# A change to a kernel

A Trainium2 kernel in raw Bass. Each change is traced through the code before it is run; then its result is given, and at the end why.

## The inputs

From the reference program:

~~~python
kernel_name = 'mk_gnn_ffn_d2_gnn_r16_70a71f'
~~~

The reference program's inputs, by name, type and shape:

~~~text
x: float32 [6250, 256]
src: int32 [100000]
dst: int32 [100000]
edge_attr_64: float32 [100000, 64]
L0_gnn_u: float32 [64, 128]
L0_gnn_W1: float32 [448, 512]
L0_gnn_b1: float32 [512]
L0_gnn_W2: float32 [512, 256]
L0_gnn_b2: float32 [256]
L0_ffn_Wr: float32 [256, 8]
L0_ffn_br: float32 [8]
L0_ffn_W1: float32 [8, 256, 512]
L0_ffn_b1: float32 [8, 512]
L0_ffn_W2: float32 [8, 512, 256]
L0_ffn_b2: float32 [8, 256]
L0_ffn_gamma: float32 [256]
L0_ffn_beta: float32 [256]
L1_gnn_W: float32 [256, 256]
L1_ffn_gate_w: float32 [256, 8]
L1_ffn_gate_b: float32 [8]
L1_ffn_w1: float32 [8, 256, 1024]
L1_ffn_b1: float32 [8, 1024]
L1_ffn_w2: float32 [8, 1024, 256]
L1_ffn_b2: float32 [8, 256]
~~~

## The kernel

This version passes the check below. Parts that the changes do not touch are left out, as marked.

~~~python
import concourse.bass as bass
from concourse import mybir
from contextlib import ExitStack
NODES, EDGES, D, DE, DG = 6250, 100000, 256, 64, 128
P = 125
T, ET = NODES // P, EDGES // P
GT = 2
G, N = T // GT, GT * P
EB = 10
B = ET // EB
K = 5
HID0, HID1, HID2 = 512, 512, 1024
E, CAP = 8, 977
SLOTS = 1000
ST = SLOTS // P
HB = B // 2
CB = (4, 12, 8, 8, 8, 20, 12, 8)
CFIRST = tuple(sum(CB[:c]) for c in range(len(CB)))
CLAST = tuple(CFIRST[c] + CB[c] - 1 for c in range(len(CB)))
GA = 14
BR = 128
TB = -(-NODES // BR)
CG = tuple(-(-((EB * P * n + TB * (BR - 1)) // BR) // GA) for n in CB)
GFIRST = tuple(sum(CG[:c]) for c in range(len(CB)))
NGA = sum(CG)
CW = DE + 1
RW = CW + 2
PB = 7
ND = 5
DB = CFIRST[ND]
CAPS = (2, 3, 2, 2, 2)
RANGES = ((288, (0, 1), 0), (352, (2,), 0), (464, (3,), 0), (304, (4,), 0), (304, (4,), 304))
SPAN = (288, 288, 352, 464, 608)
FIRST_OF = (0, 0, 2, 3, 4)
NK = 48
KD = GA * sum(CG[:ND]) + max(CAPS)
STEP_TILES = tuple(sum(CAPS[c] for c in chunks) for _, chunks, _ in RANGES)
# ... lines 38 to 45 stand in the diff
HB0 = 2 * DB
NHB = 2 * B - HB0
NB = NODES + 128
FIRST_OF_RANGE = tuple(min(r for r in range(len(RANGES)) if c in RANGES[r][1]) for c in range(ND))
MADD = tuple((r, c) for r in range(len(RANGES)) for c in RANGES[r][1])
WP = GA // 2
NV = 4
NS = 4
FAR = 65536.0
ROOT_AT = 20
XH_AT = 30
A2_AT = 42
WEIGHTS_AT = 28
ZHALF = 7
CT = ET // G
ZSEM = (0, 1, 2, 2, 3, 3, 4, 4)
HW = EB // 2
MEAN, RSTD, PROB = range(D, D + 3)
XW = D + 3
EPS = 1e-5
FMAX = 3.4028234663852886e38
class Steps:
    def __init__(self, sem=None):
        self.sem, self.base, self.k = sem, 0, 0
    def up(self):
        self.k += 1
        return 1
    def value(self):
        return self.base + self.k
def in_turns(eng, steps, body, total, head, tail, unit, first=0):
    per = 0
    for g in range(first, first + head):
        had = steps.value()
        body(g)
        per = steps.value() - had
    start = steps.value()
    with eng.Fori((first + head) // unit, (total - tail) // unit) as i:
        for s in range(unit):
            g = i * unit + s
            steps.base, steps.k = start + (g - first - head) * per, 0
            body(g, s)
            assert steps.k == per
    steps.base, steps.k = start + (total - tail - first - head) * per, 0
    for g in range(total - tail, total):
        body(g)
def turns(eng, r, turn):
    turn(r, 0)
    with eng.Fori(1, 3) as i:
        turn(r, i)
    turn(r, 3)
def uses(g, s, each):
    return g * (each // 2) + (each - s * (each // 2))
def build(nc, a, out):
    f32, f32r, bf16, i32, u32 = mybir.dt.float32, mybir.dt.float32r, mybir.dt.bfloat16, mybir.dt.int32, mybir.dt.uint32
    ALU, ACT, AX = mybir.AluOpType, mybir.ActivationFunctionType, mybir.AxisListType.X
    ctx = ExitStack()
    with ctx:
        def sb(name, shape, dt=f32):
            return ctx.enter_context(nc.sbuf_tensor(name, shape, dt))
        def sem(name):
            return ctx.enter_context(nc.semaphore(name))
        place = {}
        def area(name, shape):
            place[name] = -(-nc.sbuf_base // 32) * 32
            return sb(name, shape)
        def dram(name, rows, cols):
            return nc.dram_tensor(name, (rows, cols), f32, kind="Internal").ap()
        sorted_rows = [dram(f"sorted{c}", CG[c] * GA * BR, RW) for c in range(len(CB))]
        node_sum = [dram(f"node_sum{k}", NODES + P, D) for k in range(K)]
        hid_x = nc.dram_tensor("hid_x", (G, 128, 4 * N), f32, kind="Internal").ap()
        h_rows = dram("h_rows", NODES, D)
        h_parts = dram("h_parts", TB * BR, 2 * D)
        ends_kept = dram("ends_kept", P, 3 * ET)
        tab_kept = dram("tab_kept", BR, 2 * ND * TB + ND)
        sorted_ends = nc.dram_tensor("sorted_ends", (BR, 2, KS), f32, kind="Internal").ap()
        x3_rows = dram("x3_rows", NODES, XW)
        x_area = area("x", [128, T * D])
        x = x_area[0:P, :].rearrange("p (t d) -> p t d", t=T)
        big = area("big", [128, T * D])
        mid = area("mid", [128, 10240])
# ... lines 126 to 142 left out
        before = sb("before", [P, P])
# ... lines 144 to 198 left out
        S, o = cut(big, P, o, 2 * EB * P)
# ... lines 200 to 202 left out
        S = S.rearrange("p (s t q) -> p s t q", s=2, t=EB)
# ... lines 204 to 223 left out
        btab = big[:, 11200:11200 + 2 * ND * TB + ND]
        first_words = big[0:1, 11700:11700 + ND * TB].bitcast(i32)
# ... lines 226 to 246 left out
        keep, o = cut(mid, BR, 3200, 2 * GA * NK)
        keep = keep.rearrange("p (c t) -> p c t", c=2)
# ... lines 249 to 286 left out
        for _, c in MADD:
            m_, o = cut(mid, BR, o, TB * CAPS[c])
# ... lines 289 to 302 left out
        tab_in = ends[:, 2800:2800 + 2 * ND * TB + ND]
# ... lines 304 to 336 left out
        dst_in = [a["dst"][CFIRST[c] * EB * P:(CLAST[c] + 1) * EB * P].rearrange("(p i) -> p i", p=P) for c in range(ND)]
# ... lines 338 to 344 left out
        s_raw, s_x, s_wA, s_cst, s_wB, s_b2r = sem("raw_ends_in"), sem("x_in"), sem("wA_in"), sem("small_in"), sem("wB_in"), sem("b2rows_in")
# ... lines 346 to 352 left out
        s_keep, s_kset = sem("sorted_ends_copied"), sem("sorted_ends_placed")
# ... lines 354 to 377 left out
        s_mt = [sem(f"msg_scattered{k}") for k in range(K)]
        s_v3, s_r3, s_x3, s_t3, s_t3e, s_l3, s_l3e = sem("ln3_var"), sem("ln3_rstd"), sem("ln3_rows"), sem("ln3_T_in_psum"), sem("ln3_T_in_sbuf"), sem("gate_in_psum"), sem("gate_in_sbuf")
        s_gate, s_grk = sem("gate_args_probs_onehot_slots"), sem("gate_ranks_then_tokens_in_psum")
        s_rows, s_prob = [sem(f"x3_rows_written{i}") for i in range(2)], sem("probabilities_written")
        s_hot, s_from = sem("slot_onehots_set"), sem("slot_indices_set")
        s_xe, s_wE = [sem(f"slot_rows_in{i}") for i in range(2)], [sem(f"wE_in{i}") for i in range(2)]
        s_t5, s_t5hi, s_t5lo = sem("slots_T_in_psum"), sem("slots_T_hi"), sem("slots_T_lo")
        s_whi, s_wlo, s_h5, s_h5e, s_hhi, s_hlo = sem("wE_hi"), sem("wE_lo"), sem("ffn1_hidden_in_psum"), sem("ffn1_hidden_in_sbuf"), sem("ffn1_hidden_hi"), sem("ffn1_hidden_lo")
        s_o5, s_o5e = sem("ffn1_out_in_psum"), sem("ffn1_out_read")
        s_xn, s_y5, s_base, s_sc = sem("slot_rows_normalised"), sem("results_set"), sem("x3_written"), [sem(f"results_scattered{i}") for i in range(2)]
        s_dsel2, DSEL2 = s_aT, G
        s_adj, ADJ = s_t0, G
        s_adje, ADJE = s_t0e, G
        s_prod, PROD = s_aTe, G
        s_hin, HIN = [s_hxin[0], s_hxin[1], s_hxw], [16 * ((G + 1) // 2), 16 * (G // 2), 16 * G]
        s_radd, RADD = s_x0, G
        s_accT, ACCT = s_cmm, G
        s_upd, UPD = s_h0, 4 * G
        s_hplo, HPLO = s_h1, 2 * G
        s_endk, ENDK = s_raw, 32
        s_tabs, TABS = s_t1, G
        QN = E * ST // GT
        QE = ST // GT
        HALF = (2, 3, 6, 7)
        HALF0 = (2, 3, 6, 1)
        def chunk_of(b):
            return max(c for c in range(len(CB)) if CFIRST[c] <= b)
        def of_expert(e, es, j):
            return (e, es, j) if j < QE else (e + 1, 1 - es, j - QE)
        def weight_piece(k, w1_, w2_):
            return w1_[:, k, :] if k < 2 else w2_[:, 4 * (k - 2):4 * (k - 1), :]
        block = ctx.enter_context(nc.Block())
        @block.sync
        def _(sp):
            steps = Steps()
            def load_ends(c):
                sp.dma_start(src_i[:, CFIRST[c] * EB:(CLAST[c] + 1) * EB], src_in[c]).then_inc(s_src[min(c, 1)], 16)
                if c < ND:
                    sp.dma_start(dst_i[:, CFIRST[c] * EB:(CLAST[c] + 1) * EB], dst_in[c]).then_inc(s_src[min(c, 1)], 16)
            def load_block(b):
                c, k = chunk_of(b), b % NV
                if b >= NV:
                    sp.wait_ge(s_put[k], 16 * EB * (b // NV))
                i = (b - CFIRST[c]) * EB
                sp.dma_start(va[k][:, :, 0:DE], attr[c][:, i:i + EB, :]).then_inc(s_va[k], 16)
            def zero_region(c, j):
                sp.dma_start(sorted_z[c][:, j * GA * RW:(j + 1) * GA * RW], z[:, 0:GA * RW]).then_inc(s_zreg[ZSEM[c]], 16)
            def load_hidden(g, s=None):
                s = g % 2 if s is None else s
                if not (isinstance(g, int) and g < 2):
                    sp.wait_ge(s_h1e, g * 2 - 2)
                sp.dma_start(hx[:, s], hid_x[bass.ds(g, 1)].rearrange("a p (m n) -> p (a m) n", m=4)).then_inc(s_hxin[s], 16)
            load_ends(0)
            load_block(0)
            for c in range(1, len(CB)):
                load_ends(c)
            sp.wait_ge(s_zreg[0], 16 * CG[0])
            for b in range(1, NV):
                load_block(b)
            for j in range(ZHALF):
                zero_region(1, j)
            sp.dma_start(raw_i[:, 0], a["src"].rearrange("(c t p) -> t c p", c=8, p=P)).then_inc(s_raw, 16)
            sp.dma_start(raw_i[:, 1], a["dst"].rearrange("(c t p) -> t c p", c=8, p=P)).then_inc(s_raw, 16)
            sp.dma_start(h_parts[NODES:TB * BR, :], z[0:TB * BR - NODES, 0:2 * D]).then_inc(s_kept, 16)
            regions = [(c, j) for c in range(2, len(CB)) for j in range(CG[c])]
            for b in range(NV, B):
                load_block(b)
                for _ in range(1 + b % 2):
                    if regions:
                        zero_region(*regions.pop(0))
                if b == WEIGHTS_AT:
                    sp.wait_ge(s_rawT, 1)
                    w1 = a["L0_gnn_W1"]
                    sp.dma_start(wA1x, w1[0:D, :].rearrange("(c p) f -> p c f", p=128)).then_inc(s_wA, 16)
                    sp.dma_start(wU, w1[D + DE:D + DE + DG, :]).then_inc(s_wA, 16)
                    sp.dma_start(wA1e, w1[D:D + DE, :]).then_inc(s_wA, 16)
                    sp.dma_start(wA2, a["L0_gnn_W2"].rearrange("(c p) d -> p c d", p=128)).then_inc(s_wA, 16)
            sp.wait_ge(s_hxw, 16 * G)
            load_hidden(0)
            load_hidden(1)
            sp.wait_ge(s_sched, 1)
            sp.dma_start(ends_kept, ends[0:P, 0:KEPT]).then_inc(s_kept, 16)
            sp.dma_start(tab_kept, btab).then_inc(s_kept, 16)
            sp.wait_ge(s_kset, ND * len(KEEP_PARTS))
            sp.dma_start(sorted_ends, kept).then_inc(s_endk, 16)
            in_turns(sp, steps, load_hidden, G, 0, 3, 2, first=2)
            sp.wait_ge(s_kept, 48)
            sp.wait_ge(s_endk, ENDK + 16)
            sp.wait_ge(s_router, 2)
            for k in range(2):
                e = sp.value_load(rt_id[0:1, k:k + 1], min_val=0, max_val=E - 1)
                sp.dma_start(wB1[:, :, k * HID1:(k + 1) * HID1],
                             a["L0_ffn_W1"][bass.ds(e, 1)].rearrange("a (c p) f -> p (a c) f", p=128)).then_inc(s_wB, 16)
                sp.dma_start(wB2[:, 4 * k:4 * k + 4, :],
                             a["L0_ffn_W2"][bass.ds(e, 1)].rearrange("a (c p) d -> p (a c) d", p=128)).then_inc(s_wB, 16)
                with nc.allow_non_contiguous_dma(reason="a bias as a column"):
                    sp.dma_start(bB1[:, 4 * k:4 * k + 4],
                                 a["L0_ffn_b1"][bass.ds(e, 1)].rearrange("a (c p) -> p (a c)", p=128)).then_inc(s_wB, 16)
                sp.dma_start(b2rows[:, k, :], a["L0_ffn_b2"][bass.ds(e, 1)]).then_inc(s_b2r, 16)
            def store_h(g, s=None):
                if isinstance(g, int) and g == G - 2:
                    sp.wait_ge(s_oB, G)
                    sp.dma_start(ends[0:P, 0:KEPT], ends_kept).then_inc(s_back, 16)
                sp.wait_ge(s_hplo, HPLO + g + 1)
                sp.dma_start(h_v[:, bass.ds(g * GT, GT), :], h_row).then_inc(s_hw[0], 16)
                sp.dma_start(hp_v[:, bass.ds(g * GT, GT), :], h_part_r[:, :, :, :].bitcast(f32).rearrange("p t k d -> p t (k d)")).then_inc(s_hw[1], 16)
            in_turns(sp, steps, store_h, G, 2, 3, 2)
            sp.dma_start(tab_in, tab_kept).then_inc(s_back, 16)
            sp.dma_start(kept_dst, sorted_ends[:, 1, :]).then_inc(s_back, 16)
            sp.dma_start(kept_lo, sorted_ends[:, 0, :]).then_inc(s_back, 16)
            for k in range(2):
                sp.wait_ge(s_hw[k], 16 * G)
            def load_h(r, h, q, i, slot):
                if not (isinstance(i, int) and q + 12 * i < 3):
                    sp.wait_ge(s_prod, PROD + q + 12 * i - 2)
                sp.dma_start(h_in_r[:, slot].bitcast(f32).rearrange("p k d -> p (k d)"), h_parts.rearrange("(b p) d -> b p d", p=BR)[bass.ds(h, 1)].rearrange("a p d -> p (a d)")).then_inc(s_hin[slot], 16)
            def h_turn(r, i):
                for k in range(12):
                    q = r * TB + k + 1
                    load_h(r, i * 12 + k + 1, q, i, q % 3)
            def load_parts():
                for r in range(len(RANGES)):
                    load_h(r, 0, r * TB, 0, r * TB % 3)
                    turns(sp, r, h_turn)
            def load_dst(b, s=None):
                s = b % 2 if s is None else s
                if isinstance(b, int) and b < 2:
                    sp.wait_ge(s_t2, G)
                else:
                    sp.wait_ge(s_dsel, b - 1)
                sp.dma_start(rowb[:, s], a["dst"][bass.ds(b * (EB * P), EB * P)].partition_broadcast(P)
                             .rearrange("p (t q) -> p t q", t=EB)).then_inc(s_drow[s], 16)
            def load_tables(g, s=None):
                s = g % 2 if s is None else s
                if not (isinstance(g, int) and g < 2):
                    sp.wait_ge(s_fs, g - 1)
                for k in range(K):
                    sp.dma_start(tab[:, s, k], ns_v[k][:, bass.ds(g * GT, GT), :]).then_inc(s_drow[s], 16)
            with sp.If_eq(sp.to_reg(sp.value_load(in_order[0:1, 0:1], min_val=0, max_val=1)), 1):
                load_parts()
            with sp.Else():
                sp.wait_ge(s_branch, 1)
                in_turns(sp, steps, load_dst, B, 2, 2, 2)
                for k in range(K):
                    sp.wait_ge(s_mt[k], 16 * EB // K * B)
                in_turns(sp, steps, load_tables, G, 2, 3, 2)
            def store_x3(g, s=None):
                s = g % 2 if s is None else s
                n = bass.ds(g * GT, GT)
                sp.wait_ge(s_upd, UPD + g + 1)
                sp.dma_start(x3_v[:, n, 0:D], x[:, n, :]).then_inc(s_rows[s], 16)
                sp.dma_start(out_v[:, n, :], x[:, n, :]).then_inc(s_base, 16)
            in_turns(sp, steps, store_x3, G, 2, 3, 2)
            sp.wait_ge(s_gate, 2)
            with nc.allow_non_contiguous_dma(reason="three columns of the experts' rows"):
                sp.dma_start(x3_v[:, :, D:XW], row3).then_inc(s_prob, 16)
            def load_expert(e, s=None):
                s = e % 2 if s is None else s
                if isinstance(e, int) and e < 2:
                    if e == 0:
                        sp.wait_ge(s_gate, 4)
                else:
                    sp.wait_ge(s_y5, (e - 1) * QE)
                sp.dma_start(w1E[:, s], a["L1_ffn_w1"][bass.ds(e, 1)].rearrange("a (c p) f -> p (a c) f", p=128)).then_inc(s_wE[s], 16)
                sp.dma_start(w2E[:, s], a["L1_ffn_w2"][bass.ds(e, 1)].rearrange("a (c p) d -> p (a c) d", p=128)).then_inc(s_wE[s], 16)
                with nc.allow_non_contiguous_dma(reason="a bias as a column"):
                    sp.dma_start(b1E[:, s], a["L1_ffn_b1"][bass.ds(e, 1)].rearrange("a (c p) -> p (a c)", p=128)).then_inc(s_wE[s], 16)
# ... lines 545 to 549 left out
        @block.scalar
        def _(act):
            steps = Steps()
            act.wait_ge(s_start, 1)
            act.wait_ge(s_va[0], 16)
            for j in range(CG[0]):
                act.dma_start(sorted_z[0][:, j * GA * RW:(j + 1) * GA * RW], z[:, 0:GA * RW]).then_inc(s_zreg[ZSEM[0]], 16)
            def low_column(b):
                c, k, n = chunk_of(b), b % NV, slice(b * EB, (b + 1) * EB)
                if b == CFIRST[c]:
                    act.wait_ge(s_pos, c + 1)
                if b >= NV:
                    act.wait_ge(s_put[k], 16 * EB * (b // NV))
                act.activation(va[k][:, :, CW:CW + 1], src_lo[:, n].unsqueeze(2), ACT.Copy)
                if b < DB:
                    act.activation(va[k][:, :, CW + 1:RW], dst_p[:, n].unsqueeze(2), ACT.Copy)
                act.activation(to_row[k], pos[:, n], ACT.Copy).then_inc(s_col, 1)
            for b in range(NV):
                low_column(b)
            for j in range(ZHALF, CG[1]):
                act.dma_start(sorted_z[1][:, j * GA * RW:(j + 1) * GA * RW], z[:, 0:GA * RW]).then_inc(s_zreg[ZSEM[1]], 16)
            def row(name):
                return a[name].partition_broadcast(P)
            with nc.allow_non_contiguous_dma(reason="biases and u[0] as columns"):
                act.dma_start(b1A[:, :], a["L0_gnn_b1"].rearrange("(c p) -> p c", p=128)).then_inc(s_cst, 16)
                act.dma_start(u0[:, :], a["L0_gnn_u"][0:1, :].rearrange("a p -> p a")).then_inc(s_cst, 16)
            act.dma_start(b2A[:, :], row("L0_gnn_b2")).then_inc(s_cst, 16)
            act.dma_start(wr[:, :, :], a["L0_ffn_Wr"].rearrange("(c p) e -> p c e", p=128)).then_inc(s_cst, 16)
            act.dma_start(rt[:, 0, :], a["L0_ffn_br"].rearrange("(a e) -> a e", a=1)).then_inc(s_cst, 16)
            act.dma_start(gamma[:, :], row("L0_ffn_gamma")).then_inc(s_cst, 16)
            act.dma_start(beta[:, :], row("L0_ffn_beta")).then_inc(s_cst, 16)
            act.dma_start(wG[:, :, :], a["L1_gnn_W"].rearrange("(c p) e -> p c e", p=128)).then_inc(s_cst, 16)
            act.dma_start(gw[:, :, :], a["L1_ffn_gate_w"].rearrange("(c p) e -> p c e", p=128)).then_inc(s_cst, 16)
            act.dma_start(gb[:, :], row("L1_ffn_gate_b")).then_inc(s_cst, 16)
            for b in range(NV, XH_AT):
                low_column(b)
                j = b - NV
                if j < T // EB:
                    act.dma_start(x[:, j * EB:(j + 1) * EB, :], x_in[:, j * EB:(j + 1) * EB, :]).then_inc(s_x, 16)
            act.wait_ge(s_bA, 1)
            act.wait_ge(s_cst, 160)
            for m in range(4):
                i_ = act.activation(biasA[:, m:m + 1], ps[:, 5, m:m + 1], ACT.Identity, bias=b1A[:, m:m + 1])
            i_.then_inc(s_bAset, 1)
            act.wait_ge(s_bAset, 1)
            blocks = iter(range(XH_AT, B))
            def T0_copy(g, s):
                act.wait_ge(s_t0, g + 1)
                act.activation(xTg[:, s], ps[:, s, 0:2 * N].rearrange("p (c n) -> p c n", c=2), ACT.Copy).then_inc(s_t0e, 1)
            def hidden_x(g, s):
                for m in range(4):
                    act.wait_ge(s_h0, g * 4 + (m + 1))
                    act.activation(hT[:, s, m, :], ps[:, 5 + m % 2, 0:N], ACT.Identity, bias=biasA[:, m:m + 1]).then_inc(s_hx, 1)
                act.wait_ge(s_hx, g * 4 + 4)
                if g > 0:
                    act.wait_ge(s_hxw, g * 16)
                act.dma_start(hid_x[bass.ds(g, 1)].rearrange("a p (m n) -> p (a m) n", m=4), hT[:, s, 0:4, :]).then_inc(s_hxw, 16)
            for g in range(G):
                if g % 8 in (0, 2, 3, 5, 7):
                    low_column(next(blocks))
                T0_copy(g, g % 2)
                if g > 0:
                    hidden_x(g - 1, 1 - g % 2)
            hidden_x(G - 1, (G - 1) % 2)
            def load_sorted(g):
                c = max(c for c in range(len(CB)) if GFIRST[c] <= g)
                j, s = g - GFIRST[c], g % NS
                if j == 0:
                    for k in range(NV):
                        act.wait_ge(s_put[k], 16 * EB * ((CLAST[c] + 1) // NV))
                if g < NS:
                    act.wait_ge(s_cmm, G)
                else:
                    act.wait_ge(s_a2, g - NS + 1)
                act.dma_start(rows2[:, s], sorted_v[c][:, j * GA:(j + 1) * GA, :]).then_inc(s_srow[s], 16)
            def place_kept(c, part):
                r = FIRST_OF_RANGE[c]
                o_ = sum(CAPS[k] for k in RANGES[r][1] if k < c)
                to = kept[:, :, KEPT_AT[r]:KEPT_AT[r] + TB * STEP_TILES[r]].rearrange("p c (h k) -> p c h k", h=TB)
                act.wait_ge(s_keep, sum(CG[:c + 1]) + 1)
                with act.Fori(*KEEP_PARTS[part]) as h:
                    first = act.value_load(first_words[0:1, bass.ds(c * TB + h, 1)], min_val=0, max_val=KD - CAPS[c])
                    first = nc.s_assert_within(first, 0, KD - CAPS[c], skip_runtime_bounds_check_because="a bucket starts at a tile of its chunk")
                    act.activation(to[:, :, bass.ds(h, 1), o_:o_ + CAPS[c]].rearrange("p c a k -> p c (a k)"), keep[:, :, bass.ds(first, CAPS[c])], ACT.Copy)
                act.nop(nofuse=True).then_inc(s_kset, 1)
            groups = list(range(NGA))
            for b in blocks:
                low_column(b)
                for c in range(ND):
                    if 0 <= b - KEEP_AT[c] < len(KEEP_PARTS):
                        place_kept(c, b - KEEP_AT[c])
                for _ in range(2 + b % 2):
                    if b >= A2_AT and groups[0] < sum(CG[c] for c in range(len(CB)) if CLAST[c] + NV <= b):
                        load_sorted(groups.pop(0))
            for g in groups:
                load_sorted(g)
            act.wait_ge(s_hxw, 16 * G)
            def aT_copy(g, s):
                act.wait_ge(s_aT, g + 1)
                act.activation(aT[:, s], ps[0:DE, 6, s * N:(s + 1) * N], ACT.Copy).then_inc(s_aTe, 1)
            def hidden(g, s):
                if not (isinstance(g, int) and g < 2):
                    act.wait_ge(s_o0, g - 1)
                for j in range(2):
                    act.wait_ge(s_hadd, g * 2 + (j + 1))
                    act.activation(hT[:, s, 2 * j:2 * j + 2, :], hx[:, s, 2 * j:2 * j + 2, :], ACT.Relu).then_inc(s_h1e, 1)
            def T1_copy(g, s):
                act.wait_ge(s_t1, g + 1)
                for c in range(2):
                    i_ = act.activation(xnT[:, c, bass.ds(g * N, N)], ps[:, 7, c * N:(c + 1) * N], ACT.Copy,
                                        accum_out=msum[:, c, bass.ds(g, 1)])
                i_.then_inc(s_t1e, 1)
            def mlp(g, s=None):
                fixed = isinstance(g, int)
                s = g % 2 if s is None else s
                if not (fixed and g == G - 1):
                    hidden(g + 1, 1 - s)
                if not (fixed and g >= G - 2):
                    aT_copy(g + 2, s)
                if not (fixed and g == 0):
                    T1_copy(g - 1, 1 - s)
            aT_copy(0, 0)
            aT_copy(1, 1)
            hidden(0, 0)
            act.wait_ge(s_kept, 48)
            in_turns(act, steps, mlp, G, 2, 3, 2)
            T1_copy(G - 1, (G - 1) % 2)
            act.wait_ge(s_e1, 1)
            act.activation(rt[:, 2, :], rt[:, 1, :], ACT.Exp, accum_out=rt[:, 9, 0:1]).then_inc(s_e1x, 1)
            act.wait_ge(s_e1, 2)
            act.activation(rt[:, 5, :], rt[:, 4, :], ACT.Exp, accum_out=rt[:, 9, 2:3]).then_inc(s_e1x, 1)
            act.wait_ge(s_e1, 3)
            act.activation(rt[:, 11, 0:2], rt[:, 10, 0:2], ACT.Exp, accum_out=rt[:, 9, 4:5]).then_inc(s_e1x, 1)
            act.wait_ge(s_wbc, 1)
            act.wait_ge(s_wB, 96)
            def x_hi(g, s):
                if not (isinstance(g, int) and g < 2):
                    act.wait_ge(s_hB, g * 4 - 4)
                act.activation(xB_hi[:, s], xnT[:, :, bass.ds(g * N, N)], ACT.Copy).then_inc(s_xhi, 1)
            def T2_copy(g, s):
                act.wait_ge(s_t2, g + 1)
                act.activation(xTg[:, s], ps[:, 0, 0:2 * N].rearrange("p (c n) -> p c n", c=2), ACT.Copy).then_inc(s_t2e, 1)
            def h_copy(g, s):
                act.wait_ge(s_hm, g + 1)
                if not (isinstance(g, int) and g == 0):
                    for k in range(2):
                        act.wait_ge(s_hw[k], g * 16)
                for t in range(GT):
                    act.activation(h_row[:, t], ps[0:P, 7, t * D:(t + 1) * D], ACT.Copy, scale=dis[:, bass.ds(g * GT + t, 1)])
                    i_ = act.activation(h_part_r[:, t, 0], ps[0:P, 7, t * D:(t + 1) * D], ACT.Copy, scale=dis[:, bass.ds(g * GT + t, 1)])
                i_.then_inc(s_hrow, 1)
            def hidden0(g, s):
                def hi(i):
                    act.wait_ge(s_hBe, g * 4 + (i + 1))
                    act.activation(h_hi[:, s, 2 * i:2 * i + 2, :], h0_whole[:, s, 2 * i:2 * i + 2, :], ACT.Copy).then_inc(s_hBhi, 1)
                if not (isinstance(g, int) and g < 2):
                    act.wait_ge(s_oB, g - 1)
                for i in range(4):
                    act.wait_ge(s_hB, g * 4 + (i + 1))
                    for m in (2 * i, 2 * i + 1):
                        i_ = act.activation(h0_whole[:, s, m, :], ps[:, HALF0[i], m % 2 * N:(m % 2 + 1) * N], ACT.Gelu, bias=bB1[:, m:m + 1])
                    i_.then_inc(s_hBe, 1)
                    if i:
                        hi(i - 1)
                hi(3)
            def ffn0(g, s=None):
                fixed = isinstance(g, int)
                s = g % 2 if s is None else s
# ... lines 718 to 725 left out
            for k in range(2):
                h = slice(k * HID1, (k + 1) * HID1)
                act.activation(wB1_hi[:, :, h], wB1[:, :, h], ACT.Copy).then_inc(s_wBhi, 1)
            x_hi(0, 0)
            for k in range(2):
                h = slice(4 * k, 4 * k + 4)
                act.activation(wB2_hi[:, h, :], wB2[:, h, :], ACT.Copy, scale=wcol[:, k:k + 1]).then_inc(s_wBhi, 1)
# ... lines 733 to 739 left out
            def sources(hb, slot, gathers):
                if not (isinstance(hb, int) and hb < 4):
                    act.wait_ge(s_gk[slot], gathers * (16 * HW))
                act.activation(idx4[:, slot, :], src_f[:, bass.ds((HB0 + hb) * HW, HW)], ACT.Copy).then_inc(s_idx, 1)
# ... lines 744 to 751 left out
            def adjacency_copy(r, q, i):
# ... lines 753 to 756 left out
                act.activation(adj[:, s, 0:w], ps[:, 2 + s, 0:w], ACT.Copy).then_inc(s_adje, 1)
# ... lines 758 to 774 left out
            def msg_copy(b, s=None):
# ... lines 776 to 780 left out
                act.activation(ms[:, s].rearrange("p (h t) d -> p h (t d)", h=5), ps[0:P, 0:5, :], ACT.Copy).then_inc(s_mcp, 1)
# ... lines 782 to 793 left out
            def gate_copy(g, s=None):
                s = g % 2 if s is None else s
                act.wait_ge(s_t3, g + 1)
                act.activation(xTg[:, s], ps[:, s, 0:2 * N].rearrange("p (c n) -> p c n", c=2), ACT.Copy).then_inc(s_t3e, 1)
# ... lines 798 to 800 left out
            def split_weights(e, es, k):
                act.activation(weight_piece(k, w1_hi[es], w2_hi[es]), weight_piece(k, w1E[:, es], w2E[:, es]), ACT.Copy).then_inc(s_whi, 1)
            def T5_hi(q, s):
                act.wait_ge(s_t5, q + 1)
                act.activation(xT_hi[:, s], ps[:, s, 0:2 * N].rearrange("p (c n) -> p c n", c=2), ACT.Copy).then_inc(s_t5hi, 1)
            def hidden5(q, s, es):
                fixed = isinstance(q, int)
                def hi(i):
                    act.wait_ge(s_h5e, q * 4 + (i + 1))
                    act.activation(h_hi[:, s, 2 * i:2 * i + 2, :], h_whole[:, 2 * i:2 * i + 2, :], ACT.Copy).then_inc(s_hhi, 1)
# ... lines 811 to 846 left out
        def _(pool):
# ... lines 848 to 871 left out
            def put_rows(b, k, c):
                pool.wait_ge(s_va[k], b * 4 + (16 - 4 * k))
                pool.wait_ge(s_col, b + 1)
                pool.nop(nofuse=True)
                for i in range(EB):
                    nc.gpsimd.indirect_dma_start(sorted_rows[c], bass.IndirectOffsetOnAxis(to_row[k][:, i:i + 1], 0), va[k][:, i, :], None).then_inc(s_put[k], 16)
            def put_blocks(c, first, last):
                with pool.Fori(first // NV, last // NV) as i:
# ... lines 880 to 930 left out
            def gather_in_order(hb, s=None):
# ... lines 932 to 935 left out
                pool.nop(nofuse=True)
                for i in range(HW):
                    nc.gpsimd.indirect_dma_start(mg4[:, s, i, :], None, h_rows, bass.IndirectOffsetOnAxis(idx4[:, s, i:i + 1], 0)).then_inc(s_gk[s], 16)
            def gather(b, s):
# ... lines 940 to 942 left out
                pool.nop(nofuse=True)
                for i in range(EB):
                    nc.gpsimd.indirect_dma_start(mg[:, s, i, :], None, h_rows, bass.IndirectOffsetOnAxis(idx_a[:, s, i:i + 1], 0)).then_inc(s_gk[2 * s + i // HW], 16)
            def messages(b, s=None):
# ... lines 947 to 950 left out
                for i in range(EB):
# ... lines 952 to 954 left out
                    pool.nop(nofuse=True)
# ... lines 956 to 974 left out
            def scatter_results(q, es, j):
                pool.wait_ge(s_y5, q + 1)
                pool.nop(nofuse=True)
# ... lines 978 to 983 left out
            def expert(e, es=None):
                fixed = isinstance(e, int)
                es = e % 2 if es is None else es
                for j in range(QE):
# ... lines 988 to 992 left out
                    if not (fixed and e == E - 1):
                        if j == 0:
                            pool.wait_ge(s_from, e + 2)
                            pool.nop(nofuse=True)
# ... lines 997 to 1001 left out
            pool.nop(nofuse=True)
            for j in range(QE):
                if j >= 2:
                    pool.wait_ge(s_xe[j % 2], 16 * GT)
                    pool.nop(nofuse=True)
# ... lines 1007 to 1012 left out
        def _(dve):
# ... lines 1014 to 1018 left out
            def settle_fixed():
                settle()
                dve.nop(nofuse=True)
# ... lines 1022 to 1037 left out
            def positions(c):
# ... lines 1039 to 1044 left out
                dve.wait_ge(s_src[min(c, 1)], 16 * (len(CB) + ND - 2) if c else 32)
                if c < ND:
# ... lines 1047 to 1100 left out
                if c < ND:
                    v.tensor_copy(btab[:, c * TB:(c + 1) * TB], ps[:, 4, 64:64 + TB]).then_inc(s_dve, st.up())
                    v.tensor_scalar(btab[:, (ND + c) * TB:(ND + c + 1) * TB], ps[:, 4, 128:128 + TB], float(GFIRST[c] * GA), None, ALU.add).then_inc(s_dve, st.up())
# ... lines 1104 to 1124 left out
            def x_stats(b, s=None):
                tiles = b * 5
                dve.nop(nofuse=True)
# ... lines 1128 to 1147 left out
            for c in range(ND):
# ... lines 1149 to 1152 left out
            v.tensor_scalar(bk_ge[0:1, 0:ND * TB], btab[0:1, 0:ND * TB], float(min(CAPS)), None, ALU.is_gt).then_inc(s_dve, st.up())
            settle()
            v.tensor_scalar(bk_ge[0:1, TB:2 * TB], btab[0:1, TB:2 * TB], float(CAPS[1]), None, ALU.is_gt).then_inc(s_dve, st.up())
            settle()
            v.tensor_reduce(bk_ge[0:1, 250:251], bk_ge[0:1, 0:ND * TB], AX, ALU.add).then_inc(s_dve, st.up())
            dve.wait_ge(s_schp, 1)
            for c in range(ND):
                v.tensor_copy(btab[:, 2 * ND * TB + c:2 * ND * TB + c + 1], ps[:, 3, 2 * CFIRST[c]:2 * CFIRST[c] + 1]).then_inc(s_dve, st.up())
# ... lines 1161 to 1165 left out
            for first, last, span in [(CFIRST[c], CLAST[c] + 1, SPAN[c]) for c in range(ND)] + [(DB, B, WN)]:
                n = slice(first * EB, last * EB)
# ... lines 1168 to 1197 left out
            def sorted_hot(g, s=None, kept=True):
# ... lines 1199 to 1202 left out
                if kept:
                    v.tensor_copy(keep[:, :, bass.ds(g * GA, GA)], rows2[:, s, :, CW:RW].rearrange("p t c -> p c t")).then_inc(s_keep, 1)
# ... lines 1205 to 1209 left out
            in_turns(dve, Steps(), sorted_hot_late, NGA, 0, NGA % NS, NS, first=NK)
# ... lines 1211 to 1240 left out
            def ln_stats(rows, s, stat_, mv_, var_, ready, meanwhile=None):
                dve.nop(nofuse=True)
# ... lines 1243 to 1391 left out
            def add_range(r):
                w = RANGES[r][0]
                word = dve.value_load(range_words[0:1, r:r + 1], min_val=0, max_val=NB - w)
                word = nc.s_assert_within(word, 0, NB - w, skip_runtime_bounds_check_because="a range is set to end at NB at most")
# ... lines 1396 to 1420 left out
            def in_order_sums():
# ... lines 1422 to 1424 left out
                for r, (w, chunks, off) in enumerate(RANGES):
                    base = tab_in[:, 2 * ND * TB + chunks[0]:2 * ND * TB + chunks[0] + 1]
                    v.tensor_scalar(range_words[0:1, r:r + 1], base[0:1, :], float(off), None, ALU.add).then_inc(s_tabs, sorted_.up())
                    v.tensor_scalar(less_base[:, r:r + 1], base, -1.0, -(FARM + off + 1.0), ALU.mult, ALU.add).then_inc(s_tabs, sorted_.up())
                for k, (r, c) in enumerate(MADD):
                    v.tensor_tensor(to_rel[k], tab_in[:, c * TB:(c + 1) * TB].unsqueeze(2).to_broadcast([BR, TB, CAPS[c]]),
                                    iota_f[:, 0:CAPS[c]].unsqueeze(1).to_broadcast([BR, TB, CAPS[c]]), ALU.is_gt).then_inc(s_tabs, sorted_.up())
# ... lines 1432 to 1435 left out
                for k, (r, c) in enumerate(MADD):
                    o_ = sum(CAPS[j] for j in RANGES[r][1] if j < c)
                    n = STEP_TILES[r]
                    v.tensor_tensor(dst_rel[:, REL_AT[r]:REL_AT[r] + TB * n].rearrange("p (h k) -> p h k", h=TB)[:, :, o_:o_ + CAPS[c]],
                                    kept_dst[:, KEPT_AT[r]:KEPT_AT[r] + TB * n].rearrange("p (h k) -> p h k", h=TB)[:, :, o_:o_ + CAPS[c]],
# ... lines 1441 to 1475 left out
            def sum_tables(g, s, turn):
                c = unsorted
                dve.wait_ge(s_drow[s], turn * (16 * K) + 16 * (B // 2))
                for k in range(1, K):
                    o_ = acc[:, bass.ds(g * GT, GT), :] if k == K - 1 else yb[:, s]
                    v.tensor_tensor(o_, tab[:, s, 0] if k == 1 else yb[:, s], tab[:, s, k], ALU.add).then_inc(
# ... lines 1482 to 1511 left out
            def gate_group(g, s=None):
# ... lines 1513 to 1515 left out
                dve.nop(nofuse=True)
# ... lines 1517 to 1532 left out
            def tt(o_, i0, i1, op):
                v.tensor_tensor(o_, i0, i1, op).then_inc(s_dve, st.up())
                settle()
            def ts(o_, i0, c1, c2, op0, op1=ALU.bypass):
                v.tensor_scalar(o_, i0, c1, c2, op0, op1).then_inc(s_dve, st.up())
                settle()
            def red(o_, i_, op):
                v.tensor_reduce(o_, i_, AX, op).then_inc(s_dve, st.up())
# ... lines 1541 to 1669 left out
        def _(pe):
            steps = Steps()
            mm, tr = nc.tensor.matmul, nc.tensor.transpose
            def bucket_products(c):
# ... lines 1674 to 1680 left out
                if c < ND:
# ... lines 1682 to 1741 left out
            def bucket_sums(g, s=None):
# ... lines 1743 to 1746 left out
                for i in range(GA):
                    o_ = pe.snap(pairs[i // 2] >> 12 if i % 2 else pairs[i // 2] & 4095)
                    o_ = nc.s_assert_within(o_, 0, 7 * 512, skip_runtime_bounds_check_because="a bucket's place is at most that of the last")
                    i_ = mm(banks[:, bass.ds(o_, CW)], node_hot[:, s % 2, i, :], rows2[:, s, i, 0:CW], start=False, stop=True, skip_group_check=True)
                i_.then_inc(s_a2, 1)
            in_turns(pe, steps, bucket_sums, NGA, NS, NGA % NS, NS)
            def means_T(g, s):
# ... lines 1754 to 1758 left out
                pe.nop(nofuse=True)
# ... lines 1760 to 1831 left out
            def hidden0(g, s):
                pe.wait_ge(s_xlo, g + 1)
                for i in range(4):
                    if not (isinstance(g, int) and g == 0):
                        pe.wait_ge(s_hBe, g * 4 + (i - 3))
                    for m in (2 * i, 2 * i + 1):
                        f = slice(m * 128, (m + 1) * 128)
                        o_ = ps[:, HALF0[i], m % 2 * N:(m % 2 + 1) * N]
                        for c in range(2):
                            mm(o_, wB1_hi[:, c, f], xB_hi[:, s, c, :], start=(c == 0), stop=False)
                            mm(o_, wB1_hi[:, c, f], xB_lo[:, s, c, :], start=False, stop=False)
                            i_ = mm(o_, wB1_lo[:, c, f], xB_hi[:, s, c, :], start=False, stop=(c == 1))
                    i_.then_inc(s_hB, 1)
            def ffn0(g, s=None):
# ... lines 1846 to 1859 left out
                for t in range(GT):
                    rows, o_ = slice(t * P, (t + 1) * P), ps[0:P, 4 + s, t * D:(t + 1) * D]
                    for m in range(8):
                        mm(o_, h_hi[:, s, m, rows], wB2_hi[:, m, :], start=(m == 0), stop=False)
                        mm(o_, h_hi[:, s, m, rows], wB2_lo[:, m, :], start=False, stop=False)
                        i_ = mm(o_, h0_lo[:, s, m, rows], wB2_hi[:, m, :], start=False, stop=(m == 7))
# ... lines 1866 to 1883 left out
            def adjacency(r, q, i):
                w, chunks, _ = RANGES[r]
                s, n = q % 2, sum(CAPS[c] for c in chunks)
# ... lines 1887 to 1892 left out
            def products(r, q, i, first=False, last=False):
# ... lines 1894 to 1896 left out
                for c in range(2):
                    for k in range(2):
                        i_ = mm(ps[:, c, 0:w], h_in_r[:, slot, k, c * 128:(c + 1) * 128], adj[:, s, 0:w], start=(first and k == 0), stop=(last and k == 1))
                i_.then_inc(s_prod, 1)
            def sum_turn(r, i):
                for m in range(4):
                    for k in range(3 * m, 3 * m + 3):
                        q = r * TB + k + 1
                        adjacency(r, q, i)
                        products(r, q - 1, i, first=(isinstance(i, int) and i == 0 and k == 0))
# ... lines 1907 to 1921 left out
            def msg_sums(b, s, turns, first=False):
# ... lines 1923 to 1925 left out
                if not first:
# ... lines 1927 to 1937 left out
            with pe.Else():
                msg_sums(0, 0, 1, first=True)
# ... lines 1940 to 1981 left out
            def hidden5(q, s, es):
                pe.wait_ge(s_t5lo, q + 1)
                for i in range(4):
                    if not (isinstance(q, int) and q == 0):
                        pe.wait_ge(s_h5e, q * 4 + (i - 3))
                    for m in (2 * i, 2 * i + 1):
                        f = slice(m * 128, (m + 1) * 128)
                        for c in range(2):
                            o_ = ps[:, HALF[i], m % 2 * N:(m % 2 + 1) * N]
                            mm(o_, w1_hi[es][:, c, f], xT_hi[:, s, c, :], start=(c == 0), stop=False)
                            mm(o_, w1_hi[es][:, c, f], xT_lo[:, s, c, :], start=False, stop=False)
                            i_ = mm(o_, w1_lo[:, es, c, f], xT_hi[:, s, c, :], start=False, stop=(c == 1))
                    i_.then_inc(s_h5, 1)
            def out5(q, s, es):
# ... lines 1996 to 1999 left out
                for t in range(GT):
                    rows, o_ = slice(t * P, (t + 1) * P), ps[0:P, 4 + s, t * D:(t + 1) * D]
                    for m in range(8):
                        mm(o_, h_hi[:, s, m, rows], w2_hi[es][:, m, :], start=(m == 0), stop=False)
                        mm(o_, h_hi[:, s, m, rows], w2_lo[:, es, m, :], start=False, stop=False)
                        i_ = mm(o_, h_lo[:, s, m, rows], w2_hi[es][:, m, :], start=False, stop=(m == 7))
# ... lines 2006 to 2042 left out
~~~

## The check

Each version is built for the chip and then run in the instruction-level simulator with its race detector on. The run must end, and the outputs must be finite and agree with the reference within bounds. A version can fail by a data race, a semaphore race, a deadlock, NaN or inf, wrong values, a read of memory that it has not written, or a refusal by the build. The simulator fills memory that was never written with NaN and refuses most reads of bytes that still belong to an earlier tile.

## Change 1, to the kernel above

~~~diff
--- before.py
+++ after.py
@@ -38,8 +38,8 @@
 KEPT_AT = tuple(TB * sum(STEP_TILES[:r]) for r in range(len(RANGES) - 1)) + (TB * sum(STEP_TILES[:len(RANGES) - 2]),)
 REL_AT = tuple(TB * sum(STEP_TILES[:r]) for r in range(len(RANGES)))
 KS = TB * sum(STEP_TILES[:-1])
-KEEP_AT = (50, 56, 60, 65, 69)
-KEEP_PARTS = ((0, 13), (13, 25), (25, 37), (37, 49))
+KEEP_AT = (50, 56, 62, 68, 74)
+KEEP_PARTS = ((0, 8), (8, 16), (16, 24), (24, 32), (32, 40), (40, 49))
 assert GA * NK >= KD
 FARM = 131072.0
 WN = 96
~~~

### Trace

1. The diff, line by line.
   - `KEEP_AT` goes from (50, 56, 60, 65, 69) to (50, 56, 62, 68, 74): the scalar block at which each of five chunks starts `place_kept`.
   - `KEEP_PARTS` goes from four ranges to six. It touches the `act.Fori` bounds, the count on `s_kset`, sync's wait `ND * len(KEEP_PARTS)`, and the times at which `keep`, `first_words` and `kept` are accessed.

2. Coverage. NODES = 6250 and BR = 128 give TB = 49. The ranges 0-8, 8-16, 16-24, 24-32, 32-40 and 40-49 meet end to end and stop at 49. The last index into `first_words` is 4*49+48 = 244 of 245. The `kept` slices keep their shape, since `h` stays below TB. No bucket is skipped or placed twice.

3. Does every part find a block? ET = 800 and B = 80. The x loop consumes a block when `g % 8 in (0, 2, 3, 5, 7)`. Over g = 0..24 that is 3*5+1 = 16 blocks, 30..45. The final loop has b = 46..79. The chunks use 50..55, 56..61, 62..67, 68..73 and 74..79. The last part of chunk 4 is at 79-74 = 5, on the last trip. All 30 calls happen, with none to spare.

4. The semaphore: each call ends with `act.nop(nofuse=True).then_inc(s_kset, 1)`, so the total is 30. Sync waits for 5*6 = 30. The wait can be met only by the last part, and one engine makes all the increments. Neither a short count nor an early release appears.

5. Can the scalar queue block on `s_keep` for a group it has not loaded? CG is (7, 12, 9, 9, 9, 18, 12, 9), as n = 4 gives 87 tiles in 7 groups and n = 20 gives 243 in 18. The waits are 8, 20, 29, 38 and 47. Loads start at b = 46, two on even and three on odd blocks, after placement. Before b = 50 there are 2+3+2+3 = 10, covering 8. Before 56 there are 25, covering 20. Before 62 there are 40, covering 29. Before 68 there are 55, and before 74 the cap of 64 holds, covering 38 and 47.

6. Does the cap disturb this? CLAST is (3, 15, 23, 31, 39, 59, 71, 79). Chunks 0-4 are open at b = 46 for 46 groups. Chunk 5 opens at 63, raising the cap to 64. At b = 62 the total is 42, so the cap does not bind. `s_keep` is raised for g < 48, and 47 is reachable. NK*GA = 672 against KD = 14*46+3 = 647, so the assert holds.

7. Does sync now close a cycle? Sync waits for 30 after its block loads and both initial `load_hidden` calls. Scalar's loop waits on `s_pos`, `s_put`, `s_keep`, `s_a2` and `s_cmm`. Sync has already issued every attribute block and every zero region of its own that `s_put` needs. Scalar's later `act.wait_ge(s_kept, 48)` follows placement, and the stores that raise it do not wait for scalar's later `hidden` work. The chain goes forward only.

8. Do later placements read overwritten bytes? Chunk 4 ended at 72 and now ends at 79. DVE copies into `keep` only for groups below 48, each in its own columns. Chunk 4's read may extend past its last tile, and the wait for 47 covers the next group. DVE's late groups, from 48 on, were already loaded near b = 65 while old placements still ran, so their sharing of the interval is not new.

9. The riskiest point is b = 79: `low_column(79)` precedes the last part, so `s_col` no longer covers its activations. Could a later phase reuse `keep` or `first_words` first? Groups 76..84 of chunk 7 are never loaded in the block loop, because 79+NV = 83 exceeds b. Their `load_sorted` follows the last part, waits on all `s_put`, and then DVE and TensorE must handle nine groups. The Trainium skill (PSUM page) says a trailing nop does not signal completion, so the nop and DMA issue are no strict fence. `kept` reaches sync through that same nop form as before. The views that may reuse `keep` are defined in omitted lines, and the printed lines show no write ahead of the nine groups.

10. Does placing later harm `kept` itself? Its reader waits for all 30, and `s_endk` guards the later loads. Capacity and operand shapes are unchanged; the runtime slice remains CAPS[c] wide, and only instruction and loop counts grow.

11. Counts, coverage and load progress close. The remaining weight is on the final placement at b = 79 against reuse of `keep`; the printed chain through chunk 7's loads leaves it behind. The forecast is a pass, with a modest residual chance of a race.

Verdict before the run: it passes the check (chance of passing: 82 in 100).

### Result

The version failed with a data race.

~~~text
RaceCondition: Single-core race (core 0)
READ(mid) without proper synchronization with prior op WRITE(mid) which is Activation instruction #642, but this READ is only synchronized with Activation instructions through #641. The current op is SDMA packets on HWDGE queue of SP (qSPDynamicHW) engines 0,1,2,3,4,5,6,7,8,9,10,11,12,13,14,15 (#177 on engine 0).
Prior Instruction I-3432 : ACT Activation out=[dt.float32@mid_set:R[Activation_tmp_3430][[10240, 128], [539, 2], [1, 2]]] in=[dt.float32@mid_set:R[Activation_tmp_3422][[10240, 128], [672, 2], [1, 2]], 0, 1, 0] func=ActivationFunctionType.Copy 
Current Instruction I-330 :  SP DMACopy wait:S[sorted_ends_placed]>=30 out=[dt.float32@sorted_ends_set:[[1078, 128], [1, 1078]]] in=[dt.float32@mid_set+4544:[[10240, 128], [1, 1078]]] queue=qSPDynamicHW mode=Copy oob_is_err=True cce_op=AluOpType.bypass single_packet=False ant_dge_precooked=True  update:S[raw_ends_in]+=16
~~~

## Trying a fix

Step 9 found it: at b = 79 `s_col` no longer covers the activations, and the trailing nop signals no completion. Activation #642 is the placement left unordered before SP's read at `S[sorted_ends_placed]>=30`. Each placement must raise `s_kset` itself, giving `ND * TB` counts.

~~~diff
--- before.py
+++ after.py
@@ -459,5 +459,5 @@
             sp.dma_start(ends_kept, ends[0:P, 0:KEPT]).then_inc(s_kept, 16)
             sp.dma_start(tab_kept, btab).then_inc(s_kept, 16)
-            sp.wait_ge(s_kset, ND * len(KEEP_PARTS))
+            sp.wait_ge(s_kset, ND * TB)
             sp.dma_start(sorted_ends, kept).then_inc(s_endk, 16)
             in_turns(sp, steps, load_hidden, G, 0, 3, 2, first=2)
@@ -631,6 +631,5 @@
                     first = act.value_load(first_words[0:1, bass.ds(c * TB + h, 1)], min_val=0, max_val=KD - CAPS[c])
                     first = nc.s_assert_within(first, 0, KD - CAPS[c], skip_runtime_bounds_check_because="a bucket starts at a tile of its chunk")
-                    act.activation(to[:, :, bass.ds(h, 1), o_:o_ + CAPS[c]].rearrange("p c a k -> p c (a k)"), keep[:, :, bass.ds(first, CAPS[c])], ACT.Copy)
-                act.nop(nofuse=True).then_inc(s_kset, 1)
+                    act.activation(to[:, :, bass.ds(h, 1), o_:o_ + CAPS[c]].rearrange("p c a k -> p c (a k)"), keep[:, :, bass.ds(first, CAPS[c])], ACT.Copy).then_inc(s_kset, 1)
             groups = list(range(NGA))
             for b in blocks:
~~~

The six ranges cover 49 buckets for each of five chunks, so 245 activations raise `s_kset` and SP waits for all 245. The final increment now fires when its own copy has completed. All increments come from one engine, and the schedule is kept. The remaining risk is a wait on `s_kset` in a left-out line, or a later reuse of `keep` that the first race hid. Chance of passing: 86 in 100.

The patched version passed the check.

The run confirms that the six-way schedule passes once each copy raises `s_kset`; the patched version was not run on a chip. The patch cures the fault by moving the signal onto the placing activations, and gives up no part of the change. "Each placement must raise `s_kset` itself" is too strong: scalar's queue is FIFO, so a count on the last activation of each part would do. Nor is #642 the only placement left unordered, or one at b = 79: counting scalar's activations and DMA starts in order, #641 is the last activation of `low_column(75)`, so #642 is the first copy of the part at b = 75, and the 41 copies of the parts at b = 75 to 79 all lacked cover.

## Why change 1 failed

The deciding rule is in the Trainium skill's PSUM page: a sequencer nop follows the dispatch of earlier engine work, not its completion.

The original had the same nop, but its last part ran at b = 72. Block 75's `low_column` raised `s_col` afterwards; Pool waited for 76, and sync's `load_block(79)` for the resulting scatters, 16*10*19 = 3040 on `s_put[3]`. A chip is exposed too: the DMA can store stale ends.

The trace in hindsight. Step 4 checked only the total. It assumed that 30 increments meant 30 finished parts, and closed with "Neither a short count nor an early release appears".

Step 9 then had the cause in hand, but dismissed the reader with "`kept` reaches sync through that same nop form as before". It did not ask what had protected that form. Following `pool.wait_ge(s_col, b + 1)` into `sp.wait_ge(s_put[k], 16 * EB * (b // NV))` at b = 79 shows cover through block 75 only: past the old end at 72, short of the new end at 79.

Step 10 repeated the error, relying on "Its reader waits for all 30". Step 9 spent its effort on who overwrites `keep`, while the race was on the read of `kept`. The coverage, load counts and block counts of steps 2, 3, 5 and 6 recount correctly.

To carry over. When a change moves engine work later and its only signal is a trailing nop, find the engine-attached increment that had covered the work, and recount whether the reader's waits still reach the new last instruction or a later one. If they do not, put the increment on that instruction.
